# A change to a kernel

A Trainium2 kernel in raw Bass. Each change is traced through the code before it is run; then its result is given, and at the end why.

## The inputs

From the reference program:

~~~python
kernel_name = 'mk_seq_postln_d4_jaxref_r8_fd84b2'
~~~

The reference program's inputs, by name, type and shape:

~~~text
L0_attn_x: float32 [8, 256, 128]
L0_attn_phazor: float32 [128, 2]
L0_attn_phazor_init: float32 [128, 2]
L0_attn_last_conv_re: float32 [128]
L0_attn_last_conv_im: float32 [128]
L0_ffn_router_w: float32 [8, 128]
L0_ffn_w_gate: float32 [8, 256, 128]
L0_ffn_w_up: float32 [8, 256, 128]
L0_ffn_w_down: float32 [8, 128, 256]
L1_attn_wq: float32 [128, 128]
L1_attn_wk: float32 [128, 128]
L1_attn_wv: float32 [128, 128]
L1_attn_wo: float32 [128, 128]
L1_ffn_g1: float32 [128]
L1_ffn_g2: float32 [128]
L1_ffn_Wq: float32 [128, 128]
L1_ffn_Wkc: float32 [32, 128]
L1_ffn_Wvc: float32 [32, 128]
L1_ffn_Wo: float32 [128, 128]
L1_ffn_Wr: float32 [8, 128]
L1_ffn_expert_bias: float32 [8]
L1_ffn_sW1: float32 [128, 128]
L1_ffn_sW2: float32 [128, 128]
L1_ffn_sW3: float32 [128, 128]
L1_ffn_eW1: float32 [8, 128, 128]
L1_ffn_eW2: float32 [8, 128, 128]
L1_ffn_eW3: float32 [8, 128, 128]
L2_attn_Wq: float32 [128, 128]
L2_attn_bq: float32 [128]
L2_attn_Wk: float32 [128, 128]
L2_attn_bk: float32 [128]
L2_attn_Wv: float32 [128, 128]
L2_attn_bv: float32 [128]
L2_attn_Wo: float32 [128, 128]
L2_attn_bo: float32 [128]
L2_ffn_integration_weight: float32 [128]
L2_ffn_mu: float32 [128]
L2_ffn_router_w1: float32 [128, 32]
L2_ffn_router_b1: float32 [32]
L2_ffn_router_w2: float32 [32, 8]
L2_ffn_router_b2: float32 [8]
L2_ffn_halt_w1: float32 [128, 32]
L2_ffn_halt_b1: float32 [32]
L2_ffn_halt_w2: float32 [32, 1]
L2_ffn_halt_b2: float32 [1]
L2_ffn_expert_w1: float32 [8, 256, 64]
L2_ffn_expert_b1: float32 [8, 64]
L2_ffn_expert_w2: float32 [8, 64, 384]
L2_ffn_expert_b2: float32 [8, 384]
L2_ffn_shared_w1: float32 [256, 64]
L2_ffn_shared_b1: float32 [64]
L2_ffn_shared_w2: float32 [64, 384]
L2_ffn_shared_b2: float32 [384]
L2_ffn_shared_weight: float32 []
L2_ffn_refine_w1: float32 [128, 256]
L2_ffn_refine_b1: float32 [256]
L2_ffn_refine_w2: float32 [256, 128]
L2_ffn_refine_b2: float32 [128]
L3_attn_q_w: float32 [128, 128]
L3_attn_q_b: float32 [128]
L3_attn_k_w: float32 [128, 128]
L3_attn_k_b: float32 [128]
L3_attn_v_w: float32 [128, 128]
L3_attn_v_b: float32 [128]
L3_attn_pk_w: float32 [128, 128]
L3_attn_pk_b: float32 [128]
L3_attn_pv_w: float32 [128, 128]
L3_attn_pv_b: float32 [128]
L3_ffn_centroid: float32 [8, 128]
L3_ffn_Wg: float32 [8, 128, 342]
L3_ffn_bg: float32 [8, 342]
L3_ffn_W1: float32 [8, 128, 342]
L3_ffn_b1: float32 [8, 342]
L3_ffn_W2: float32 [8, 342, 128]
L3_ffn_b2: float32 [8, 128]
~~~

## The kernel

This version passes the check below. Parts that the changes do not touch are left out, as marked.

~~~python
from contextlib import ExitStack
import concourse.bass as bass
from concourse import mybir
ALU = mybir.AluOpType
ACT = mybir.ActivationFunctionType
F32 = mybir.dt.float32
BF16 = mybir.dt.bfloat16
U32 = mybir.dt.uint32
AX_X = mybir.AxisListType.X
D = 128
SEQ = 256
BATCH = 8
CHUNKS = 2
PER_CHUNK = 2
PASSES = BATCH // (CHUNKS * PER_CHUNK)
TOK = SEQ * PER_CHUNK
TILES = TOK // 128
# ... lines 18 to 25 left out
RING_H, RING_S = 8, 3
# ... lines 27 to 38 left out
W_DYN = dict(ro_w1=32, ro_w2=8, ha_w1=32, ha_w2=128, ex_w1=1024, ex_w2=1536, sh_w1=128, sh_w2=384,
# ... lines 40 to 48 left out
    def at(self, *event):
        return self.order[event]
def spread(ap, axis, n):
    dims = [list(x) for x in ap.ap]
    return bass.AP(ap.tensor, ap.offset, dims[:axis] + [[0, n]] + dims[axis:])
def build(nc, x_in, packs, out):
    with ExitStack() as ctx:
        def sb(name, shape, dt=F32):
            return ctx.enter_context(nc.sbuf_tensor(name, shape, dt))
# ... lines 58 to 62 left out
        CH = range(CHUNKS)
        B2 = range(PER_CHUNK)
# ... lines 65 to 67 left out
        def part(pack, name):
            at = 0
            for n, width in PACKS[pack].items():
                if n == name:
                    return w[pack][:, at:at + width]
                at += width
            raise KeyError(name)
        ident = part("const", "ident")
# ... lines 76 to 78 left out
        hid = sb("hid", [128, RING_H, TOK])
# ... lines 80 to 87 left out
        stats = sb("stats", [128, TILES, 6])
        mv = sb("mv", [128, TILES, 2])
        rstd = sb("rstd", [128, TILES])
        expo = sb("expo", [128, 3, 4])
        small = sb("small", [128, 14, 64])
# ... lines 93 to 101 stand in the diff
        def slot(i):
            return work[:, i, :]
# ... lines 104 to 116 left out
        filled = ctx.enter_context(nc.semaphore("psum_filled"))
# ... lines 118 to 139 left out
        resid = signal("resid", [(s, c) for s in ("C", "D1", "E", "F", "G") for c in CH])
        roped = signal("roped", [(c, n) for c in CH for n in ("q", "qs", "k", "ks")])
        rope_sum = signal("rope_sum", [(c, n) for c in CH for n in ("q", "k")])
        v_ready = signal("v_ready", [(s, c) for s in ("C", "D1") for c in CH])
        lat_qk = signal("lat_qk", [(c, n) for c in CH for n in ("q", "k")])
        units = [("C", c, u) for c in CH for u in range(4)] + [("D1", c, u) for c in CH for u in range(8)]
        masked = signal("masked", [u for u in units if u[0] == "C"])
        maxed = signal("maxed", units)
        probs = signal("probs", units)
        probs_t = signal("probs_t", units)
        attended = signal("attended", units)
        att_t = signal("att_t", [(s, c) for s in ("C", "D1") for c in CH])
        loc_qk = signal("loc_qk", [(c, n) for c in CH for n in ("q", "k")])
        loc_v = signal("loc_v", [(c, b) for c in CH for b in B2])
        lunits = [(c, b, j) for c in CH for b in B2 for j in range(4)]
        loc_masked = signal("loc_masked", lunits)
        loc_max = signal("loc_max", lunits)
        loc_shift = signal("loc_shift", lunits)
        loc_exp = signal("loc_exp", lunits)
        loc_inv = signal("loc_inv", lunits)
        loc_p = signal("loc_p", lunits)
        loc_pt = signal("loc_pt", lunits)
        loc_own = signal("loc_own", [(c, b, h) for c in CH for b in B2 for h in range(2)])
        loc_out = signal("loc_out", [(c, b, h) for c in CH for b in B2 for h in range(2)])
# ... lines 164 to 193 left out
        def bank(*key):
            return ps[fills[key] % BANKS]
        def full(*key):
            return fills[key] + 1
# ... lines 198 to 201 left out
        def tiles(ap):
            return ap.rearrange("p (t d) -> p t d", t=TILES)
        FFN = {
            "B": (8, 2, 128, "ffn0"),
            "D2": (9, 1, 128, "ffn1"),
# ... lines 207 to 213 stand in the diff
            return 8 + 5 * c
        def a_k(c):
            return 9 + 5 * c
        def a_v(c):
            return 10 + 5 * c
        def a_o(c):
# ... lines 220 to 226 stand in the diff
        def slot_weight(c, k):
# ... lines 228 to 242 left out
        def _(pe):
            readers = []
            def begin(key, *drained_by):
                n = len(readers)
                if n >= BANKS:
                    for s, e in readers[n - BANKS]:
                        pe.wait_ge(s.s, s.at(*e))
                fills[key] = n
                readers.append(drained_by)
                return ps[n % BANKS]
            def turned(key, src, *drained_by):
                bk = begin(key, *drained_by)
                for t in range(TILES):
                    last = nc.tensor.transpose(bk[:, t * 128:(t + 1) * 128], src(t), ident)
                last.then_inc(filled, 1)
            def chunk_turned(s, c, norm, src):
                pe.wait_ge(normed.s, normed.at(norm, c))
                turned((s, c, "xt"), lambda t: src[:, c, t, :], (xt_ready, (s, c)))
            def whole(key, lhsT, rhs, rows, *drained_by):
                bk = begin(key, *drained_by)
                nc.tensor.matmul(seqs(bk[0:rows, :]) if len(rhs.shape) == 3 else bk[0:rows, :], lhsT, rhs,
                                 start=True, stop=True).then_inc(filled, 1)
            def by_token(key, lhsT, rhs, cols, *drained_by):
                bk = begin(key, *drained_by)
# ... lines 267 to 271 left out
            def experts(s, c):
                n_e, nf, rows, pack = FFN[s]
# ... lines 274 to 286 left out
                pe.wait_ge(landed[pack], 16)
                for e in range(n_e):
                    for f in range(nf):
                        j = e * nf + f
                        whole((s, c, "gate", j), gate[:, j * rows:(j + 1) * rows], xtv(c), rows,
                              (silu, (s, c, j)))
                        whole((s, c, "up", j), up[:, j * rows:(j + 1) * rows], xtv(c), rows,
                              (hidden, (s, c, j)))
# ... lines 295 to 307 stand in the diff
                    if s == "C":
                        nc.tensor.matmul(bk[:, 0:128], q[r, b * 256:b * 256 + 128],
                                         k[r, b * 256:b * 256 + 128], start=True, stop=True)
                        last = nc.tensor.matmul(bk[:, 128:384], q[r, b * 256 + 128:b * 256 + 256],
                                                k[r, b * 256:b * 256 + 256], start=True, stop=True)
                    else:
                        for i in range(2):
                            last = nc.tensor.matmul(bk[:, i * 256:(i + 1) * 256],
# ... lines 316 to 332 stand in the diff
                    pe.wait_ge(probs_t.s, probs_t.at(s, c, u))
                    blocks = [(0, 0), (1, 0), (1, 1)] if s == "C" else [(0, 0), (0, 1), (1, 0), (1, 1)]
                    for i, (qt, key) in enumerate(blocks):
                        first = i == 0 or blocks[i - 1][0] != qt
                        end = i == len(blocks) - 1 or blocks[i + 1][0] != qt
# ... lines 338 to 369 stand in the diff
                    bk = begin(("E", c, "v", b), (loc_v, (c, b)))
                    for i in range(4):
                        for h in range(2):
                            last = nc.tensor.matmul(bk[64 * h:64 * h + 64, i * 128:(i + 1) * 128],
# ... lines 374 to 395 stand in the diff
                    for half in range(2):
                        bk = begin(("E", c, "av", b, half), (loc_own, (c, b, half)))
                        r = slice(64 * half, 64 * half + 64)
                        for j in range(4):
# ... lines 400 to 421 stand in the diff
                pe.wait_ge(ro_hid.s, ro_hid.at(c))
# ... lines 423 to 425 left out
                bk = begin(("F", c, "oht"), (oh_t, (c,)))
# ... lines 427 to 435 left out
            def dynamics_step(n, c):
# ... lines 437 to 439 left out
                for h in HN:
                    bk = begin(("F", n, c, h), (gelu, (n, c, h)))
                    rows = 32 if h == "halt" else 64 if h == "sh" else 128
# ... lines 443 to 493 left out
            def look_back(c):
# ... lines 495 to 502 left out
                by_token(("G", c, "v"), xt_tile(c), part(wt, "v"), 128, (look_v, (c, "v")))
# ... lines 504 to 527 left out
                av = look_e(c)
# ... lines 529 to 550 left out
            with pe.Fori(0, PASSES) as p:
# ... lines 552 to 563 left out
                for c in CH:
                    chunk_turned("C", c, "b", x)
                    pe.wait_ge(xt_ready.s, xt_ready.at("C", c))
                    pe.wait_ge(landed["att1"], 16)
# ... lines 568 to 581 stand in the diff
                    by_token(("D2", c, "logits"), xt_tile(c), part("lat", "router"), E8, (logits, ("D2", c)))
                    experts("D2", c)
                for c in CH:
# ... lines 585 to 591 stand in the diff
                    pe.wait_ge(landed["dyn"], 16)
# ... lines 593 to 622 left out
        def _(dve):
# ... lines 624 to 631 left out
            def step(ins):
                after(mark(ins))
# ... lines 634 to 644 left out
            dve.wait_ge(landed["cols"], 16)
# ... lines 646 to 688 left out
            def norm(n, c, src):
                for t in range(TILES):
                    last = V.bn_stats(stats[:, t, :], src(t))
                step(last)
                for t in range(TILES):
                    last = V.bn_aggr(mv[:, t, :], stats[:, t, :])
                last.then_inc(power_in.s, 1)
                dve.wait_ge(power_in.s, power_in.at(n, c))
                dve.wait_ge(power_out.s, power_out.at(n, c))
                for t in range(TILES):
                    last = V.tensor_scalar(x[:, c, t, :], src(t), mv[:, t, 0:1], rstd[:, t:t + 1],
                                           ALU.subtract, ALU.mult)
                last.then_inc(normed.s, 1)
                dve.wait_ge(normed.s, normed.at(n, c))
# ... lines 703 to 780 left out
                step(V.tensor_tensor(lg, lg, spread(part("rows", "e_bias"), 1, TILES), ALU.add))
# ... lines 782 to 817 left out
            def experts(s, c, router):
                n_e, nf, rows, pack = FFN[s]
# ... lines 820 to 835 left out
                for e in range(n_e):
# ... lines 837 to 851 left out
                    if e >= 1:
# ... lines 853 to 871 stand in the diff
                        V.tensor_reduce(nm[:, 0:1], sm[:, 0:128], AX_X, ALU.max, negate=True)
                        V.tensor_reduce(nm[:, 1:2], sm[:, 128:384], AX_X, ALU.max,
                                        negate=True).then_inc(maxed.s, 1)
                    else:
# ... lines 876 to 896 stand in the diff
                dve.wait_ge(resid.s, resid.at(s, c))
                if bias is not None:
# ... lines 899 to 927 stand in the diff
                        v = own.rearrange("p (i h q) -> p i h q", i=4, h=4)
                        V.tensor_tensor(v, bank("E", c, "av", b, half).rearrange("p (i h q) -> p i h q", i=4, h=4),
                                        spread(spread(part("const", "own_head"), 1, 4), 3, 32),
                                        ALU.mult).then_inc(loc_own.s, 1)
                        dve.wait_ge(loc_own.s, loc_own.at(c, b, half))
# ... lines 933 to 945 stand in the diff
                softmax_in("F", c, lg)
                top = top2(softmax_out("F", c))
                step(V.tensor_tensor(small1(S_M), top[:, :, 0], top[:, :, 1], ALU.add))
                step(V.reciprocal(small1(S_A), small1(S_M)))
# ... lines 950 to 1001 left out
            def look_back(c):
                prod = seqs(slot(G_PROD))
                for name, dst, bias, rows in (("v", tiles(slot(G_V)), "v_b", 128), ("vp", tiles(slot(G_VPREV))[0:32], "v_b", 32),
                                              ("pv", tiles(slot(G_PV)), "pv_b", 128)):
                    dve.wait_ge(filled, full("G", c, name))
                    V.tensor_tensor(dst, tiles(bank("G", c, name)[0:rows, :]),
                                    spread(part("rows", bias)[0:rows, :], 1, TILES), ALU.add).then_inc(look_v.s, 1)
# ... lines 1009 to 1028 left out
                V.tensor_scalar(small1(S_P), bank("G", c, "dot")[:, 0:TILES], scale, None,
                                ALU.mult).then_inc(look_dot.s, 1)
# ... lines 1031 to 1056 left out
                dve.wait_ge(filled, full("G", c, "av"))
                for t in range(TILES):
                    last = V.scalar_tensor_tensor(x[:, c, t, :], bank("G", c, "av")[:, t * 128:(t + 1) * 128],
                                                  small1(S_M)[:, t:t + 1], x[:, c, t, :], ALU.mult, ALU.add)
                last.then_inc(resid.s, 1)
                dve.wait_ge(resid.s, resid.at("G", c))
            with dve.Fori(0, PASSES) as p:
# ... lines 1064 to 1090 left out
                for c in CH:
                    q, k = seqs(slot(a_q(c))), seqs(slot(a_k(c)))
                    for name, dst, tab in (("q", slot(a_q(c)), "ropeC"), ("qs", slot(A_T1), "ropeS"),
                                           ("k", slot(a_k(c)), "ropeC"), ("ks", slot(A_T2), "ropeS")):
                        dve.wait_ge(filled, full("C", c, name))
                        if c == 1 and name in ("qs", "ks"):
# ... lines 1097 to 1108 stand in the diff
                    dve.wait_ge(resid.s, resid.at("D1", c))
                    rms("d2", c, lambda t: y[:, t, :])
                    step(V.tensor_tensor(x[:, c], x[:, c], y, ALU.add))
                for c in CH:
                    latent_router_a(c)
# ... lines 1114 to 1121 stand in the diff
                    if i == 0:
                        dynamics_pick(*nc_)
# ... lines 1124 to 1127 left out
                for c in CH:
                    dve.wait_ge(filled, full("F", c, "zt"))
                    V.scalar_tensor_tensor(x[:, c], x[:, c], 2.0, tiles(bank("F", c, "zt")[:]), ALU.mult,
                                           ALU.add).then_inc(resid.s, 1)
                    dve.wait_ge(resid.s, resid.at("F", c))
# ... lines 1133 to 1136 left out
                for c in CH:
# ... lines 1138 to 1140 left out
                    V.tensor_tensor(x[:, c], tiles(bank("H", c, "b2")[:]), x[:, c], ALU.add).then_inc(b2_in.s, 1)
# ... lines 1142 to 1145 left out
        def _(act):
            A = nc.scalar
            count = [0]
            def step(ins):
                ins.then_inc(act_step, 1)
                count[0] += 1
                act.wait_ge(act_step, count[0])
# ... lines 1153 to 1161 left out
            def turned(s, c, gain=None):
                act.wait_ge(filled, full(s, c, "xt"))
                src = seqs(bank(s, c, "xt")[:])
                if gain is None:
                    A.activation(xtv(c), src, ACT.Copy).then_inc(xt_ready.s, 1)
                else:
                    A.activation(xtv(c), src, ACT.Copy, scale=gain).then_inc(xt_ready.s, 1)
            def small_exp(s, c, cols):
                act.wait_ge(exp_in.s, exp_in.at(s, c))
                A.activation(small[:, 11, 0:cols], small[:, 10, 0:cols], ACT.Exp).then_inc(exp_out.s, 1)
            def experts(s, c, routers):
                n_e, nf, rows, pack = FFN[s]
                for j in range(n_e * nf):
# ... lines 1175 to 1177 left out
                    src, dst = bank(s, c, "gate", j)[0:rows, :], gate_act[0:rows, j % RING_S, :]
                    if s == "H":
                        A.activation(dst, src, ACT.Silu, bias=col("bg", j, rows)).then_inc(silu.s, 1)
                    else:
# ... lines 1182 to 1223 stand in the diff
                for h in range(4):
                    last = A.activation(q4[:, :, h, :], src, ACT.Identity, bias=cc(C_BQM + h),
                                        scale=part("const", "head_rows")[:, h:h + 1])
                last.then_inc(loc_qk.s, 1)
# ... lines 1228 to 1244 stand in the diff
                             bias=col("ro_b1", 0, 32)).then_inc(ro_hid.s, 1)
                small_exp("F", c, TILES * E8)
                act.wait_ge(filled, full("F", c, "oht"))
                A.copy(oht(c), seqs(bank("F", c, "oht")[0:32, :]))
                A.copy(ohb[:, c, :], bank("F", c, "oht")[0:32, :]).then_inc(oh_t.s, 1)
                for k in range(2):
                    act.wait_ge(filled, full("F", c, "wb", k))
                    A.activation(slot_weight(c, k), bank("F", c, "wb", k)[:], ACT.Copy,
                                 scale=cc(C_OMSW)).then_inc(slot_w.s, 1)
            def dynamics_hidden(n, c):
# ... lines 1255 to 1258 left out
                for h in HN:
                    act.wait_ge(filled, full("F", n, c, h))
                    rows, dst, bias = {"halt": (32, F_HALT, col("ha_b1", 0, 32)),
# ... lines 1262 to 1288 left out
            def refine(c):
# ... lines 1290 to 1294 left out
                A.activation(slot(F_REF + 3 * c + 2), bank("F", c, "refined")[:], ACT.Identity, bias=cc(C_RB2),
                             scale=col("iw")).then_inc(ref_out.s, 1)
            def look_back(c):
# ... lines 1298 to 1303 left out
                A.copy(pht[:, c, :, 1:1 + SEQ], seqs(bank("G", c, "ph")[:])).then_inc(look.s, 1)
# ... lines 1305 to 1312 left out
                A.activation(small[:, 11, 0:TILES], small[:, 10, 0:TILES], ACT.Exp).then_inc(look_exp.s, 1)
                act.wait_ge(filled, full("G", c, "own"))
                A.copy(slot(G_AT), bank("G", c, "own")[:]).then_inc(look_at.s, 1)
                act.wait_ge(filled, full("G", c, "prev"))
                A.copy(slot(G_APREV)[0:32, :], bank("G", c, "prev")[0:32, :]).then_inc(look_at.s, 1)
            with act.Fori(0, PASSES) as p:
                act.wait_ge(input_landed, 16 * CHUNKS * p + 16 * CHUNKS)
                act.sem_inc(pass_begun, 1)
                for c in CH:
                    turned("B", c)
                    experts("B", c, {1: ("B", 64)})
                for c in CH:
# ... lines 1325 to 1331 stand in the diff
                        act.wait_ge(filled, full("D1", c, name))
# ... lines 1333 to 1345 stand in the diff
                for i, nc_ in enumerate(its):
# ... lines 1347 to 1357 left out
                for c in CH:
                    turned("H", c)
                    experts("H", c, {2: ("H", 4)})
                    act.wait_ge(filled, full("H", c, "wt"))
                    A.copy(slot(H_WT + c)[0:E8, :], bank("H", c, "wt")[0:E8, :]).then_inc(we_t.s, 1)
                act.sem_inc(pass_done, 1)
        @block.gpsimd
        def _(pool):
            G = nc.gpsimd
# ... lines 1367 to 1377 left out
            def step(ins):
                ins.then_inc(pool_step, 1)
                count[0] += 1
                pool.wait_ge(pool_step, count[0])
            def power(n, c):
# ... lines 1383 to 1390 left out
                    step(G.tensor_scalar(rstd[:], rstd[:], RMS_EPS, 1.0, ALU.add, ALU.mult))
# ... lines 1392 to 1397 stand in the diff
                for c in CH:
                    G.tensor_tensor(seqs(slot(8 * c + 1)), xtv(c), spread(inject[:, 1, :], 1, 2),
# ... lines 1400 to 1402 left out
                    G.tensor_tensor(gr, gr, spread(turn[:, 0, 0:256], 1, 2), ALU.mult).then_inc(conv_cos.s, 1)
# ... lines 1404 to 1406 left out
                for c in CH:
# ... lines 1408 to 1429 stand in the diff
                        power(n, c)
                for c in CH:
# ... lines 1432 to 1435 left out
        def _(sp):
# ... lines 1437 to 1495 left out
    def f(name):
        return np.asarray(i[name])
# ... lines 1498 to 1509 left out
    cols = dict(
        ph_re=column(ph[:, 0]), ph_im=column(ph[:, 1]), pi_re=column(pi[:, 0]), pi_im=column(pi[:, 1]),
        lc_re=column(f("L0_attn_last_conv_re")), lc_im=column(f("L0_attn_last_conv_im")),
        g1=column(f("L1_ffn_g1")), g2=column(f("L1_ffn_g2")), bq=column(f("L2_attn_bq")),
        bk=column(f("L2_attn_bk")), q_b=column(f("L3_attn_q_b")), k_b=column(f("L3_attn_k_b")),
        pk_b=column(f("L3_attn_pk_b")), mu=column(f(g + "mu")), iw=column(f(g + "integration_weight")),
# ... lines 1516 to 1520 left out
    rows = dict(bv=across(f("L2_attn_bv")), bo=across(f("L2_attn_bo")), e_bias=across(f("L1_ffn_expert_bias")),
                ro_b2=across(f(g + "router_b2")), v_b=across(f("L3_attn_v_b")), pv_b=across(f("L3_attn_pv_b")),
                centroid=f("L3_ffn_centroid").T)
# ... lines 1524 to 1535 left out
    att2 = dict(q=f("L2_attn_Wq"), k=f("L2_attn_Wk"), v=f("L2_attn_Wv"), o=f("L2_attn_Wo"))
# ... lines 1537 to 1553 left out
    return dict(cols=cols, const=const, stage=const, rows=rows, ffn0=ffn0, att1=att1, lat=lat, ffn1=ffn1, att2=att2,
                dyn=dyn, att3=att3, ffn3=ffn3)
# ... lines 1556 to 1564 left out
    for pack, parts in pack_inputs(inputs).items():
# ... lines 1566 to 1574 left out
~~~

## The check

Each version is built for the chip and then run in the instruction-level simulator with its race detector on. The run must end, and the outputs must be finite and agree with the reference within bounds. A version can fail by a data race, a semaphore race, a deadlock, NaN or inf, wrong values, a read of memory that it has not written, or a refusal by the build. The simulator fills memory that was never written with NaN and refuses most reads of bytes that still belong to an earlier tile. The race detector takes semaphore waits and drains, with what follows from them, as order. Queue order serves between TensorE's matmuls and transposes, except in the row-tile case below; on another engine it does not order a compute instruction's write after an earlier compute instruction's read, whatever the distance. It also counts as data races, when nothing orders them, two engines on one PSUM bank and 32-partition quadrant, reads included; two matmuls from different row tiles of one tiling mode into one bank and quadrant; and two Pool instructions in which different Q7 cores both read or both write the same 16 partitions, the cores being counted from each operand's start partition. A wait on an engine's compute instruction covers its earlier compute instructions. Most reads of SBUF or PSUM bytes last written under another tensor's name are refused, padding included.

## Change 1, to the kernel above

~~~diff
--- before.py
+++ after.py
@@ -93,9 +93,9 @@
         idx = sb("idx", [128, TILES, E8], U32)
         oh = sb("oh", [128, TILES, 4, E8])
         dense = sb("dense", [128, CHUNKS, TILES, E8])
-        rowsum = sb("rowsum", [128, 4, 2])
-        negmax = sb("negmax", [128, 4, 2])
-        lsm = sb("lsm", [128, 4, 2, 8])
+        rowsum = sb("rowsum", [128, 8, 2])
+        negmax = sb("negmax", [128, 8, 2])
+        lsm = sb("lsm", [128, 8, 2, 8])
         ohb = sb("ohb", [32, CHUNKS, TOK], BF16)
         slot_b = sb("slot_b", [32, 8 * 128], BF16)
         ps = [ctx.enter_context(nc.psum_tensor(f"bank{i}", [128, TOK], F32)) for i in range(BANKS)]
@@ -207,7 +207,7 @@
             "H": (8, 3, M3, "ffn3"),
         }
         ATT = {"C": (2, 64, "att1"), "D1": (4, 32, "lat")}
-        A_S, A_P, A_PT = (0, 1), (2, 3), (4, 5)
+        A_S, A_P, A_PT = (0, 1, 20), (2, 3, 21), (4, 5, 22)
         A_T1, A_T2 = 6, 7
         A_Y = 18
         def a_q(c):
@@ -220,7 +220,10 @@
             return 11 + 5 * c
         def a_ot(c):
             return 12 + 5 * c
-        L_S, L_PT, L_Q, L_V, L_O, L_OWN = 0, 4, 8, 16, 20, 22
+        L_S, L_Q, L_V, L_O, L_OWN = 0, 8, 16, 20, 22
+        batches = [(c, b) for c in CH for b in B2]
+        def local_slot(c, b, j):
+            return lunits.index((c, b, j)) % 8
         def local_q(c):
             return work[:, L_Q + 4 * c:L_Q + 4 * c + 4, :].rearrange("p s (n q) -> p (s n) q", q=128)
         F_EX, F_SH, F_HALT, F_CTRL, F_VEL, F_HS, F_XM, F_REF = 2, 6, 7, 8, 20, 22, 23, 2
@@ -295,13 +298,18 @@
                     if e >= 1:
                         down_product(e - 1)
                 down_product(n_e - 1)
-            def attention(s, c):
+            def attention(s):
                 heads, hd, pack = ATT[s]
-                q, k, v, o = (slot(f(c)) for f in (a_q, a_k, a_v, a_o))
-                vt = v[:, 0:TILES * heads * hd // (4 if s == "D1" else 1)].rearrange("p (t d) -> p t d", t=TILES)
-                n_u = PER_CHUNK * heads
-                def scores(u):
+                todo = [u[1:] for u in units if u[0] == s]
+                def scores(c, u):
                     b, h = divmod(u, heads)
+                    q, k = slot(a_q(c)), slot(a_k(c))
+                    if u == 0:
+                        pe.wait_ge(v_ready.s, v_ready.at(s, c))
+                        if s == "C":
+                            pe.wait_ge(rope_sum.s, rope_sum.at(c, "k"))
+                        else:
+                            pe.wait_ge(lat_qk.s, lat_qk.at(c, "k"))
                     r = slice(h * hd, (h + 1) * hd)
                     drained = (masked, (s, c, u)) if s == "C" else (probs, (s, c, u))
                     bk = begin((s, c, "score", u), drained)
@@ -316,17 +324,19 @@
                                                     q[r, b * 256 + i * 128:b * 256 + i * 128 + 128],
                                                     k[r, b * 256:b * 256 + 256], start=True, stop=True)
                     last.then_inc(filled, 1)
-                def turn_probs(u):
-                    n = units.index((s, c, u)) % 2
+                def turn_probs(c, u):
+                    n = units.index((s, c, u)) % 3
                     bk = begin((s, c, "pt", u), (probs_t, (s, c, u)))
                     pe.wait_ge(probs.s, probs.at(s, c, u))
                     for i in range(3 if s == "C" else 4):
                         last = nc.tensor.transpose(bk[:, i * 128:(i + 1) * 128],
                                                    slot(A_P[n])[:, i * 128:(i + 1) * 128], ident)
                     last.then_inc(filled, 1)
-                def values(u):
+                def values(c, u):
                     b, h = divmod(u, heads)
-                    n = units.index((s, c, u)) % 2
+                    n = units.index((s, c, u)) % 3
+                    v = slot(a_v(c))
+                    vt = v[:, 0:TILES * heads * hd // (4 if s == "D1" else 1)].rearrange("p (t d) -> p t d", t=TILES)
                     pt = slot(A_PT[n])
                     vc = slice(h * hd, (h + 1) * hd) if s == "C" else slice(0, 32)
                     bk = begin((s, c, "av", u), (attended, (s, c, u)))
@@ -338,32 +348,29 @@
                         last = nc.tensor.matmul(bk[:, qt * hd:(qt + 1) * hd], pt[:, i * 128:(i + 1) * 128],
                                                 vt[:, 2 * b + key, vc], start=first, stop=end)
                     last.then_inc(filled, 1)
-                pe.wait_ge(v_ready.s, v_ready.at(s, c))
-                if s == "C":
-                    pe.wait_ge(rope_sum.s, rope_sum.at(c, "k"))
-                else:
-                    pe.wait_ge(lat_qk.s, lat_qk.at(c, "k"))
-                scores(0)
-                for u in range(n_u):
-                    if u + 1 < n_u:
-                        scores(u + 1)
-                    turn_probs(u)
-                    if u >= 1:
-                        values(u - 1)
-                values(n_u - 1)
-                pe.wait_ge(attended.s, attended.at(s, c, n_u - 1))
-                ov = tiles(o)
-                turned((s, c, "ot"), lambda t: ov[:, t, :], (att_t, (s, c)))
-                ot = slot(a_ot(c))
-                bk = begin((s, c, "proj"), (resid, (s, c)))
-                pe.wait_ge(att_t.s, att_t.at(s, c))
-                for t in range(TILES):
-                    last = nc.tensor.matmul(bk[:, t * 128:(t + 1) * 128], ot[:, t * 128:(t + 1) * 128],
-                                            part(pack, "o"), start=True, stop=True)
-                last.then_inc(filled, 1)
-            def local_attention(c):
+                scores(*todo[0])
+                scores(*todo[1])
+                for i, cu in enumerate(todo):
+                    if i + 2 < len(todo):
+                        scores(*todo[i + 2])
+                    turn_probs(*cu)
+                    if i >= 1:
+                        values(*todo[i - 1])
+                values(*todo[-1])
+                for c in CH:
+                    ov = tiles(slot(a_o(c)))
+                    pe.wait_ge(attended.s, attended.at(s, c, PER_CHUNK * heads - 1))
+                    turned((s, c, "ot"), lambda t: ov[:, t, :], (att_t, (s, c)))
+                for c in CH:
+                    ot = slot(a_ot(c))
+                    bk = begin((s, c, "proj"), (resid, (s, c)))
+                    pe.wait_ge(att_t.s, att_t.at(s, c))
+                    for t in range(TILES):
+                        last = nc.tensor.matmul(bk[:, t * 128:(t + 1) * 128], ot[:, t * 128:(t + 1) * 128],
+                                                part(pack, "o"), start=True, stop=True)
+                    last.then_inc(filled, 1)
+            def local_projections(c):
                 wt = "att2"
-                q4 = local_q(c)
                 whole(("E", c, "q"), part(wt, "q"), xtv(c), 128, (loc_qk, (c, "q")))
                 whole(("E", c, "k"), part(wt, "k"), xtv(c), 128, (loc_qk, (c, "k")))
                 for b in B2:
@@ -374,22 +381,24 @@
                                                     xt[:, c, b, 64 * i + 32 * h:64 * i + 32 * h + 64],
                                                     part(wt, "v"), start=True, stop=True)
                     last.then_inc(filled, 1)
-                pe.wait_ge(loc_qk.s, loc_qk.at(c, "k"))
-                def scores(b, j):
+            def local_attention():
+                def scores(c, b, j):
                     bk = begin(("E", c, "score", b, j), (loc_masked, (c, b, j)))
+                    q4 = local_q(c)
+                    pe.wait_ge(loc_qk.s, loc_qk.at(c, "k"))
                     r = slice(32 * j, 32 * j + 32)
                     for n in range(8):
                         last = nc.tensor.matmul(bk[:, n * 64:(n + 1) * 64], q4[r, 8 * b + n, :],
                                                 kt[r, c, b, 32 * n:32 * n + 64], start=True, stop=True)
                     last.then_inc(filled, 1)
-                def turn_probs(b, j):
+                def turn_probs(c, b, j):
                     bk = begin(("E", c, "pt", b, j), (loc_pt, (c, b, j)))
                     pe.wait_ge(loc_p.s, loc_p.at(c, b, j))
                     for i in range(4):
                         last = nc.tensor.transpose(bk[:, i * 128:(i + 1) * 128],
-                                                   slot(L_S + j)[:, i * 128:(i + 1) * 128], ident)
+                                                   slot(L_S + local_slot(c, b, j))[:, i * 128:(i + 1) * 128], ident)
                     last.then_inc(filled, 1)
-                def values(b):
+                def values(c, b):
                     vw = tiles(slot(L_V + 2 * c + b))
                     pe.wait_ge(loc_pt.s, loc_pt.at(c, b, 3))
                     pe.wait_ge(loc_v.s, loc_v.at(c, b))
@@ -400,22 +409,29 @@
                             for i in range(4):
                                 last = nc.tensor.matmul(bk[32 * j:32 * j + 32, i * 128:(i + 1) * 128],
                                                         vw[r, i, 32 * j:32 * j + 32],
-                                                        slot(L_PT + j)[r, i * 128:(i + 1) * 128],
+                                                        hid[r, local_slot(c, b, j), i * 128:(i + 1) * 128],
                                                         start=True, stop=True)
                         last.then_inc(filled, 1)
-                for b in B2:
+                def projection(c):
+                    ot = slot(L_O + c)
+                    bk = begin(("E", c, "proj"), (resid, ("E", c)))
+                    pe.wait_ge(loc_out.s, loc_out.at(c, 1, 1))
+                    for t in range(TILES):
+                        last = nc.tensor.matmul(bk[:, t * 128:(t + 1) * 128], ot[:, t * 128:(t + 1) * 128],
+                                                part("att2", "o"), start=True, stop=True)
+                    last.then_inc(filled, 1)
+                for j in range(4):
+                    scores(*batches[0], j)
+                for i, cb in enumerate(batches):
+                    for j in range(4 if i + 1 < len(batches) else 0):
+                        scores(*batches[i + 1], j)
+                    if i >= 1:
+                        values(*batches[i - 1])
                     for j in range(4):
-                        scores(b, j)
-                    for j in range(4):
-                        turn_probs(b, j)
-                    values(b)
-                ot = slot(L_O + c)
-                bk = begin(("E", c, "proj"), (resid, ("E", c)))
-                pe.wait_ge(loc_out.s, loc_out.at(c, 1, 1))
-                for t in range(TILES):
-                    last = nc.tensor.matmul(bk[:, t * 128:(t + 1) * 128], ot[:, t * 128:(t + 1) * 128],
-                                            part(wt, "o"), start=True, stop=True)
-                last.then_inc(filled, 1)
+                        turn_probs(*cb, j)
+                projection(0)
+                values(*batches[-1])
+                projection(1)
             def dynamics_router(c):
                 whole(("F", c, "ro"), part("dyn", "ro_w1"), xtv(c), 32, (ro_hid, (c,)))
                 rh = hid[:, c, :]
@@ -568,14 +584,14 @@
                     for name in ("q", "qs", "k", "ks"):
                         whole(("C", c, name), part("att1", name), xtv(c), 128, (roped, (c, name)))
                     by_token(("C", c, "v"), xt_tile(c), part("att1", "v"), 128, (v_ready, ("C", c)))
-                    attention("C", c)
+                attention("C")
                 for c in CH:
                     chunk_turned("D1", c, "d1", nx)
                     pe.wait_ge(xt_ready.s, xt_ready.at("D1", c))
                     for name in ("q", "k"):
                         whole(("D1", c, name), part("lat", name), xtv(c), 128, (lat_qk, (c, name)))
                     by_token(("D1", c, "v"), xt_tile(c), part("lat", "v"), 32, (v_ready, ("D1", c)))
-                    attention("D1", c)
+                attention("D1")
                 for c in CH:
                     chunk_turned("D2", c, "d2", nx)
                     pe.wait_ge(xt_ready.s, xt_ready.at("D2", c))
@@ -585,7 +601,8 @@
                     chunk_turned("E", c, "d", x)
                     pe.wait_ge(xt_ready.s, xt_ready.at("E", c))
                     pe.wait_ge(landed["att2"], 16)
-                    local_attention(c)
+                    local_projections(c)
+                local_attention()
                 for c in CH:
                     chunk_turned("F", c, "e", x)
                     pe.wait_ge(xt_ready.s, xt_ready.at("F", c))
@@ -853,19 +870,19 @@
                         add_expert(e - 1)
                 add_expert(n_e - 1)
                 dve.wait_ge(mixed.s, mixed.at(s, c, n_e - 1))
-            def attention(s, c):
+            def attention(s):
                 heads, hd, pack = ATT[s]
-                n_u = PER_CHUNK * heads
+                todo = [u[1:] for u in units if u[0] == s]
                 scale = 1.0 if s == "C" else float(1.0 / hd ** 0.5)
-                def maxima(u):
+                def maxima(c, u):
                     n = units.index((s, c, u))
                     bk = bank(s, c, "score", u)
                     dve.wait_ge(filled, full(s, c, "score", u))
-                    nm = negmax[:, n % 4, :]
+                    nm = negmax[:, n % 8, :]
                     if s == "C":
-                        sm = slot(A_S[n % 2])
-                        if n >= 2:
-                            dve.wait_ge(probs.s, probs.at(*units[n - 2]))
+                        sm = slot(A_S[n % 3])
+                        if n >= 3:
+                            dve.wait_ge(probs.s, probs.at(*units[n - 3]))
                         V.tensor_tensor(sm[:, 0:384], bk[:, 0:384], part("const", "causal"),
                                         ALU.add).then_inc(masked.s, 1)
                         dve.wait_ge(masked.s, masked.at(s, c, u))
@@ -876,21 +893,21 @@
                         step(V.tensor_reduce(nm, bk[:].rearrange("p (i k) -> p i k", i=2), AX_X, ALU.max,
                                              negate=True))
                         V.tensor_scalar(nm, nm, scale, None, ALU.mult).then_inc(maxed.s, 1)
-                def normalise(u):
+                def normalise(c, u):
                     n = units.index((s, c, u))
                     b, h = divmod(u, heads)
                     dve.wait_ge(probs.s, probs.at(s, c, u))
-                    step(V.reciprocal(rowsum[:, n % 4, :], rowsum[:, n % 4, :]))
+                    step(V.reciprocal(rowsum[:, n % 8, :], rowsum[:, n % 8, :]))
                     dve.wait_ge(filled, full(s, c, "av", u))
                     o = tiles(slot(a_o(c)))[:, 2 * b:2 * b + 2, h * hd:(h + 1) * hd]
                     V.tensor_tensor(o, bank(s, c, "av", u)[:, 0:2 * hd].rearrange("p (i d) -> p i d", i=2),
-                                    spread(rowsum[:, n % 4, :], 2, hd), ALU.mult).then_inc(attended.s, 1)
-                for u in range(n_u):
-                    maxima(u)
-                    if u >= 2:
-                        normalise(u - 2)
-                normalise(n_u - 2)
-                normalise(n_u - 1)
+                                    spread(rowsum[:, n % 8, :], 2, hd), ALU.mult).then_inc(attended.s, 1)
+                for i, cu in enumerate(todo):
+                    maxima(*cu)
+                    if i >= 3:
+                        normalise(*todo[i - 3])
+                for cu in todo[-3:]:
+                    normalise(*cu)
             def add_projection(s, c, bias=None):
                 dve.wait_ge(filled, full(s, c, "proj"))
                 V.tensor_tensor(x[:, c], tiles(bank(s, c, "proj")[:]), x[:, c], ALU.add).then_inc(resid.s, 1)
@@ -899,29 +916,31 @@
                     step(V.tensor_tensor(x[:, c], x[:, c], spread(bias, 1, TILES), ALU.add))
             def x_tiles(c):
                 return lambda t: x[:, c, t, :]
-            def local_attention(c):
+            def local_values(c):
                 for b in B2:
                     dve.wait_ge(filled, full("E", c, "v", b))
                     V.tensor_tensor(tiles(slot(L_V + 2 * c + b)), tiles(bank("E", c, "v", b)[:]),
                                     spread(part("rows", "bv"), 1, 4), ALU.add).then_inc(loc_v.s, 1)
+            def local_attention():
                 def maxima(u):
                     i = lunits.index(u)
-                    s8 = slot(L_S + u[2])
+                    s8 = slot(L_S + i % 8)
                     dve.wait_ge(filled, full("E", c, "score", *u[1:]))
-                    if i >= 4:
-                        q = lunits[i - 4]
+                    if i >= 8:
+                        q = lunits[i - 8]
                         dve.wait_ge(filled, full("E", q[0], "pt", *q[1:]))
                     V.scalar_tensor_tensor(s8, bank("E", c, "score", *u[1:])[:], float(1.0 / 8 ** 0.5),
                                            part("const", "window"), ALU.mult, ALU.add).then_inc(loc_masked.s, 1)
                     dve.wait_ge(loc_masked.s, loc_masked.at(*u))
-                    V.tensor_reduce(lsm[:, u[2], 0, :], s8.rearrange("p (n k) -> p n k", n=8), AX_X,
+                    V.tensor_reduce(lsm[:, i % 8, 0, :], s8.rearrange("p (n k) -> p n k", n=8), AX_X,
                                     ALU.max).then_inc(loc_max.s, 1)
                 def sums(u):
+                    i = lunits.index(u) % 8
                     dve.wait_ge(loc_exp.s, loc_exp.at(*u))
-                    step(V.tensor_reduce(lsm[:, u[2], 1, :], slot(L_S + u[2]).rearrange("p (n k) -> p n k", n=8),
+                    step(V.tensor_reduce(lsm[:, i, 1, :], slot(L_S + i).rearrange("p (n k) -> p n k", n=8),
                                          AX_X, ALU.add))
-                    V.reciprocal(lsm[:, u[2], 1, :], lsm[:, u[2], 1, :]).then_inc(loc_inv.s, 1)
-                def gather(b):
+                    V.reciprocal(lsm[:, i, 1, :], lsm[:, i, 1, :]).then_inc(loc_inv.s, 1)
+                def gather(c, b):
                     own, o = slot(L_OWN), slot(L_O + c).rearrange("p (b i h q) -> p b i h q", b=2, i=4, h=2)
                     for half in range(2):
                         dve.wait_ge(filled, full("E", c, "av", b, half))
@@ -933,13 +952,21 @@
                         V.tensor_reduce(o[:, b, :, half, :], v.rearrange("p i h q -> p i q h"), AX_X,
                                         ALU.add).then_inc(loc_out.s, 1)
                         dve.wait_ge(loc_out.s, loc_out.at(c, b, half))
-                for b in B2:
+                def finish(c):
+                    add_projection("E", c, part("rows", "bo"))
+                    norm("e", c, x_tiles(c))
+                for j in range(4):
+                    maxima((*batches[0], j))
+                for i, cb in enumerate(batches):
+                    for j in range(4 if i + 1 < len(batches) else 0):
+                        maxima((*batches[i + 1], j))
                     for j in range(4):
-                        maxima((c, b, j))
-                    for j in range(4):
-                        sums((c, b, j))
-                    gather(b)
-                add_projection("E", c, part("rows", "bo"))
+                        sums((*cb, j))
+                    if i >= 1:
+                        gather(*batches[i - 1])
+                finish(0)
+                gather(*batches[-1])
+                finish(1)
             def dynamics_router(c):
                 lg = read_logits("F", c)
                 step(V.tensor_tensor(lg, lg, spread(part("rows", "ro_b2"), 1, TILES), ALU.add))
@@ -1097,12 +1124,13 @@
                             dve.wait_ge(rope_sum.s, rope_sum.at(0, name[0]))
                         V.tensor_tensor(seqs(dst), seqs(bank("C", c, name)[:]),
                                         spread(part("const", tab), 1, 2), ALU.mult).then_inc(roped.s, 1)
-                    attention("C", c)
+                attention("C")
+                for c in CH:
                     add_projection("C", c)
                     norm("c", c, x_tiles(c))
                     rms("d1", c, x_tiles(c))
-                for c in CH:
-                    attention("D1", c)
+                attention("D1")
+                for c in CH:
                     y = tiles(slot(A_Y + c))
                     dve.wait_ge(filled, full("D1", c, "proj"))
                     V.tensor_tensor(y, tiles(bank("D1", c, "proj")[:]), x[:, c], ALU.add).then_inc(resid.s, 1)
@@ -1114,8 +1142,8 @@
                     experts("D2", c, {1: latent_router_b, 2: latent_router_c})
                     norm("d", c, x_tiles(c))
                 for c in CH:
-                    local_attention(c)
-                    norm("e", c, x_tiles(c))
+                    local_values(c)
+                local_attention()
                 for c in CH:
                     dynamics_router(c)
                 for i, nc_ in enumerate(its):
@@ -1182,42 +1210,44 @@
                         A.activation(dst, src, ACT.Silu).then_inc(silu.s, 1)
                     if j in routers:
                         small_exp(routers[j][0], c, routers[j][1])
-            def attention(s, c):
+            def attention(s):
                 heads, hd, pack = ATT[s]
-                n_u = PER_CHUNK * heads
-                def exponentials(u):
+                todo = [u[1:] for u in units if u[0] == s]
+                def exponentials(c, u):
                     n = units.index((s, c, u))
                     act.wait_ge(maxed.s, maxed.at(s, c, u))
-                    if n >= 2:
-                        q = units[n - 2]
+                    if n >= 3:
+                        q = units[n - 3]
                         act.wait_ge(filled, full(q[0], q[1], "pt", q[2]))
-                    if n >= 4:
-                        act.wait_ge(attended.s, attended.at(*units[n - 4]))
-                    pr, nm, rs = slot(A_P[n % 2]), negmax[:, n % 4, :], rowsum[:, n % 4, :]
+                    if n >= 8:
+                        act.wait_ge(attended.s, attended.at(*units[n - 8]))
+                    pr, nm, rs = slot(A_P[n % 3]), negmax[:, n % 8, :], rowsum[:, n % 8, :]
                     if s == "C":
-                        src, cuts, scale = slot(A_S[n % 2]), ((0, 128), (128, 384)), 1.0
+                        src, cuts, scale = slot(A_S[n % 3]), ((0, 128), (128, 384)), 1.0
                     else:
                         src, cuts, scale = bank(s, c, "score", u), ((0, 256), (256, 512)), float(hd ** -0.5)
                     for i, (lo, hi) in enumerate(cuts):
                         last = A.activation(pr[:, lo:hi], src[:, lo:hi], ACT.Exp, bias=nm[:, i:i + 1], scale=scale,
                                             accum_out=rs[:, i:i + 1])
                     last.then_inc(probs.s, 1)
-                def turned_probs(u):
+                def turned_probs(c, u):
                     n = units.index((s, c, u))
                     act.wait_ge(filled, full(s, c, "pt", u))
-                    if n >= 2:
-                        q = units[n - 2]
+                    if n >= 3:
+                        q = units[n - 3]
                         act.wait_ge(filled, full(q[0], q[1], "av", q[2]))
                     cols = 384 if s == "C" else 512
-                    A.copy(slot(A_PT[n % 2])[:, 0:cols], bank(s, c, "pt", u)[:, 0:cols]).then_inc(probs_t.s, 1)
-                exponentials(0)
-                for u in range(n_u):
-                    if u + 1 < n_u:
-                        exponentials(u + 1)
-                    turned_probs(u)
-                act.wait_ge(filled, full(s, c, "ot"))
-                A.copy(slot(a_ot(c)), bank(s, c, "ot")[:]).then_inc(att_t.s, 1)
-            def local_attention(c):
+                    A.copy(slot(A_PT[n % 3])[:, 0:cols], bank(s, c, "pt", u)[:, 0:cols]).then_inc(probs_t.s, 1)
+                exponentials(*todo[0])
+                exponentials(*todo[1])
+                for i, cu in enumerate(todo):
+                    if i + 2 < len(todo):
+                        exponentials(*todo[i + 2])
+                    turned_probs(*cu)
+                for c in CH:
+                    act.wait_ge(filled, full(s, c, "ot"))
+                    A.copy(slot(a_ot(c)), bank(s, c, "ot")[:]).then_inc(att_t.s, 1)
+            def local_projections(c):
                 q4 = local_q(c).rearrange("p n (h q) -> p n h q", h=4)
                 act.wait_ge(filled, full("E", c, "q"))
                 src = bank("E", c, "q")[:].rearrange("p (n q) -> p n q", q=32)
@@ -1228,17 +1258,21 @@
                 act.wait_ge(filled, full("E", c, "k"))
                 A.activation(kt[:, c, :, PAD:PAD + SEQ], seqs(bank("E", c, "k")[:]), ACT.Identity,
                              bias=col("bk")).then_inc(loc_qk.s, 1)
-                for b in B2:
+            def local_attention():
+                def exponentials(c, b):
                     for j in range(4):
+                        s8 = slot(L_S + local_slot(c, b, j))
                         act.wait_ge(loc_shift.s, loc_shift.at(c, b, j))
-                        A.activation(slot(L_S + j), slot(L_S + j), ACT.Exp).then_inc(loc_exp.s, 1)
+                        A.activation(s8, s8, ACT.Exp).then_inc(loc_exp.s, 1)
+                exponentials(*batches[0])
+                for i, (c, b) in enumerate(batches):
+                    if i + 1 < len(batches):
+                        exponentials(*batches[i + 1])
                     for j in range(4):
                         act.wait_ge(filled, full("E", c, "pt", b, j))
-                        i = lunits.index((c, b, j))
-                        if i >= 4:
-                            pc, pb, _ = lunits[i - 4]
-                            act.wait_ge(filled, full("E", pc, "av", pb, 1))
-                        A.copy(slot(L_PT + j), bank("E", c, "pt", b, j)[:]).then_inc(loc_pt.s, 1)
+                        if i >= 2:
+                            act.wait_ge(filled, full("E", batches[i - 2][0], "av", batches[i - 2][1], 1))
+                        A.copy(hid[:, local_slot(c, b, j), :], bank("E", c, "pt", b, j)[:]).then_inc(loc_pt.s, 1)
             def dynamics_router(c):
                 act.wait_ge(filled, full("F", c, "ro"))
                 A.activation(hid[0:32, c, :], bank("F", c, "ro")[0:32, :], ACT.Gelu,
@@ -1325,7 +1359,7 @@
                     turned("C", c)
                     act.wait_ge(filled, full("C", c, "v"))
                     A.copy(slot(a_v(c)), bank("C", c, "v")[:]).then_inc(v_ready.s, 1)
-                    attention("C", c)
+                attention("C")
                 for c in CH:
                     turned("D1", c, col("g1"))
                     for name, dst in (("q", a_q(c)), ("k", a_k(c))):
@@ -1333,13 +1367,14 @@
                         A.copy(slot(dst), bank("D1", c, name)[:]).then_inc(lat_qk.s, 1)
                     act.wait_ge(filled, full("D1", c, "v"))
                     A.copy(slot(a_v(c))[:, 0:128], bank("D1", c, "v")[:, 0:128]).then_inc(v_ready.s, 1)
-                    attention("D1", c)
+                attention("D1")
                 for c in CH:
                     turned("D2", c, col("g2"))
                     experts("D2", c, {0: ("D2", 32), 1: ("D2w", 4)})
                 for c in CH:
                     turned("E", c)
-                    local_attention(c)
+                    local_projections(c)
+                local_attention()
                 for c in CH:
                     turned("F", c)
                     dynamics_router(c)
@@ -1392,6 +1427,22 @@
                 else:
                     step(G.tensor_scalar(rstd[:], mv[:, :, 1], LN_EPS, 1.0, ALU.add, ALU.mult))
                 G.tensor_tensor(rstd[:], rstd[:], expo[:, 0, :], ALU.pow).then_inc(power_out.s, 1)
+            def local_attention():
+                def scaled(c, b, row, sem, at, op, done):
+                    for j in range(4):
+                        i = local_slot(c, b, j)
+                        v = slot(L_S + i).rearrange("p (n k) -> p n k", n=8)
+                        pool.wait_ge(sem, at(c, b, j))
+                        G.tensor_tensor(v, v, spread(lsm[:, i, row, :], 2, 64), op).then_inc(done, 1)
+                def shift(c, b):
+                    scaled(c, b, 0, loc_max.s, loc_max.at, ALU.subtract, loc_shift.s)
+                def divide(c, b):
+                    scaled(c, b, 1, loc_inv.s, loc_inv.at, ALU.mult, loc_p.s)
+                shift(*batches[0])
+                for i, cb in enumerate(batches):
+                    if i + 1 < len(batches):
+                        shift(*batches[i + 1])
+                    divide(*cb)
             with pool.Fori(0, PASSES) as p:
                 pool.wait_ge(input_landed, 16 * CHUNKS * p + 16 * CHUNKS)
                 pool.sem_inc(pass_begun, 1)
@@ -1408,22 +1459,14 @@
                     for name, dst, t in (("q", a_q(c), A_T1), ("k", a_k(c), A_T2)):
                         pool.wait_ge(roped.s, roped.at(c, name + "s"))
                         G.tensor_tensor(slot(dst), slot(dst), slot(t), ALU.add).then_inc(rope_sum.s, 1)
+                for c in CH:
                     power("c", c)
                     power("d1", c)
                 for n in ("d2", "d"):
                     for c in CH:
                         power(n, c)
-                for c in CH:
-                    for b in B2:
-                        for j in range(4):
-                            pool.wait_ge(loc_max.s, loc_max.at(c, b, j))
-                            v = slot(L_S + j).rearrange("p (n k) -> p n k", n=8)
-                            G.tensor_tensor(v, v, spread(lsm[:, j, 0, :], 2, 64),
-                                            ALU.subtract).then_inc(loc_shift.s, 1)
-                        for j in range(4):
-                            pool.wait_ge(loc_inv.s, loc_inv.at(c, b, j))
-                            v = slot(L_S + j).rearrange("p (n k) -> p n k", n=8)
-                            G.tensor_tensor(v, v, spread(lsm[:, j, 1, :], 2, 64), ALU.mult).then_inc(loc_p.s, 1)
+                local_attention()
+                for c in CH:
                     power("e", c)
                 for n in ("f", "g"):
                     for c in CH:
~~~

### Trace

1. The hunks, in order.
- Tables: `rowsum`, `negmax`, `lsm` go from 4 to 8 entries.
- Slots: `A_S`, `A_P`, `A_PT` gain work slots 20, 21, 22. `L_PT` goes; `batches` and `local_slot` (index % 8) arrive.
- PE `attention(s)`: both chunks in one stream, scores two units ahead, then both `ot`, then both `proj`.
- PE local: split into `local_projections(c)` and one `local_attention()`. Probabilities' transposes are read from `hid`.
- PE main: calls moved out of the chunk loops.
- DVE attention: `% 3` and `% 8` slots, `normalise` three behind.
- DVE local: `local_values`, maxima one batch ahead, `gather` one behind, `finish`.
- DVE main, ACT attention, ACT local, ACT main: same restructuring; transposes copied to `hid`.
- Pool: rope sums before powers; `shift` one batch ahead of `divide`.

2. Space and names. Growth is 32+32+256 = 320 bytes per partition, too small to sum. `F_XM = 23` already indexes `work`, so slots 20 to 22 exist. `a_q..a_ot` take 8 to 17 and `A_Y` 18 and 19, so the new slots overlap nothing shown in C or D1. `batches` uses `CH` and `B2`, and `local_slot` uses `lunits`, all defined earlier. Whether an unseen line keeps phase B data in slots 20 to 22 is not shown.

3. Is semaphore order still the declared order? `resid`: C0, C1, D1 0, D1 1, E0, E1 through `finish(0)`, `finish(1)`. `roped`, `rope_sum`, `lat_qk`, `loc_qk` and `loc_v` are chunk-major and `v_ready` is C0, C1, D1 0, D1 1, as the loops issue them. `todo` keeps `units` order and `batches` keeps `lunits` order. Powers remain c0, d1 0, c1, d1 1, matching DVE's `norm`/`rms` loop. All match.

4. C attention, PE banks. One bank holds 512 fp32, and the Trainium skill's PSUM page gives eight banks per partition; taking BANKS = 8 (its line is left out), number the fills from 0: s0 s1 s2 pt0 | s3=4 pt1=5 av0=6 | s4=7 pt2=8 av1=9 | ... s7=16 pt5 av4 | pt6=19 av5=20 | pt7=21 av6=22 | av7=23 | ot0=24 ot1=25 proj0=26 proj1=27. In the middle, s(i+2) waits on pt(i-3), pt(i) on av(i-4), av(i-1) on s(i). The last is met, since `turn_probs(i)` already waited `probs(i)`. At the end, pt7 waits on s6 masked, av7 on `attended` 3, proj0 on `attended` 4. DVE runs `normalise(3)` at index 6. None points forward.

5. Can the lookahead of two lock the engines? ACT at trip i runs exp(i+2) before `turned_probs(i)`. It needs `maxed`(i+2), pt(i-1) and, from n = 8, `attended`(n-8). DVE reaches maxima(i+2) after normalise(i-2), which needs av(i-2). PE issued that in trip i-1, on probs_t(i-2), which ACT made in trip i-2. First trip: exp2 needs score 2, which PE issues before pt0. DVE normalise(0) follows maxima(3); score 3 needs only pt0 before it, and av0 needs probs 1 and probs_t 0. Last trip: no exp, only `turned_probs(7)`. D1 has the same shape with 16 units. No cycle.

6. Reuse of the three-deep slots. DVE writes `A_S[n % 3]` after `probs`(n-3), which covers ACT's read and, through `maxed`, DVE's own reductions. ACT writes `A_P[n % 3]` after pt(n-3), and `A_PT[n % 3]` after av(n-3). At n = 8, the first D1 unit, the predecessor is n = 5 in C; `fills` holds its key.

7. Does anything order `negmax` in D1, where maxima has no `probs` wait? At n = 16 (i = 8), entry 0 was read by exp of n = 8. Trip i = 7 ran `normalise(todo[4])`, waiting for `probs` of n = 12. For n = 8 to 15 the old readers are C units, complete before the projections. `rowsum` is rewritten by ACT after `act.wait_ge(attended.s, attended.at(*units[n - 8]))`, behind DVE's last read.

8. Rope temporaries are shared by chunks. DVE's c = 1 writes to slots 6 and 7 wait for `rope_sum.at(0, name[0])`. Pool now does the four sums with no power between, chunk 0's first, so that wait is met. PE waits `rope_sum.at(c, "k")` at u == 0 for each chunk, and `v_ready` with it.

9. E banks. Chunk projections are 0 to 9 (xt,q,k,v,v twice), s b0 10-13, s b1 14-17, pt b0 18-21, s b2 22-25, av b0 26-27, pt b1 28-31, s b3 32-35, av b1 36-37, pt b2 38-41, av b2 42-43, pt b3 44-47, proj0 48, av b3 49-50, proj1 51. Waits eight back: 10 on loc_qk(0,k); 13 on xt_ready(E,1); 18 on masked b0; 26 on loc_pt b0; 30 on masked b2; 34 on loc_own b0; 44 on loc_own b1; 48 on loc_pt b2 j2; 50 on loc_own b2; 51 likewise.

10. Against DVE: maxima b0, b1, sums b0; maxima b2, sums b1, gather b0; maxima b3, sums b2, gather b1; sums b3, gather b2, finish 0, gather b3, finish 1. Fill 34 needs gather b0, which needs fills 26-27 and sums b1. Fill 44 needs gather b1, ahead of sums b3. proj0 needs loc_out(0,1,1), gather b1. Fill 50 needs gather b2, before `finish(0)`. Finish 0 waits only for fill 48 and Pool's power e, after divide b3, whose sums precede. No cycle.

11. Against ACT and Pool: divide b0 sits behind shift b1, whose maxima precede sums b0. ACT's exp b1 sits before the pt b0 copies and needs only shift b1. In trip 2, copies of pt b2 wait av b0; in trip 3, pt b3 waits av b1. Both are already issued by PE. Met.

12. Reuse in E. Unit 8 rewrites slot 0 after the fill of pt(unit 0), which followed `loc_p`; that covers Pool's two in-place operations and both `lsm` reads. DVE's own reduce in `sums` is stepped before `loc_inv`. The single slot `L_OWN` is guarded by the `loc_out` wait after each half. `L_O + c` is per chunk.

13. Who held work slots 4 to 7 and `hid` before? Slots 4 and 5 were read by PE in D1, slots 6 and 7 by Pool; DVE waited for later fills, which carry both. `hid` was read by D2's down products on PE. ACT writes it only after an E pt fill, later on the same PE queue. The rewrite by batch i of slots (4i..4i+3) % 8 waits `av` half 1 of batch i-2, after half 0's reads. In F, ACT writes `hid[0:32, c]` after F's `ro` fill, behind every E product.

14. Operand legality: `hid` is fp32, 128 partitions, SBUF, full-width copies `[128, 512]`, and `hid[r, slot, ...]` starts at partition 0 or 64 like `vw[r]`. The two halves of a batch have banks of their own, so their row tiles do not share one; where a bank is reused, `begin` first waits for the readers of the fill eight back. Pool's operands all start at partition 0 in SBUF, so each core keeps its own 16 partitions.

15. Weighing. No fault is found. The riskiest new access is the transposes' home in `hid`, closed by `act.wait_ge(filled, full("E", batches[i - 2][0], "av", batches[i - 2][1], 1))`; next is `negmax` in D1, closed by `dve.wait_ge(probs.s, probs.at(s, c, u))` in the earlier `normalise`. What remains is the unseen use of slots 20 to 22. The forecast is a pass.

Verdict before the run: it passes the check (chance of passing: 90 in 100).

### Result

The version deadlocked.

~~~text
DeadlockException: Deadlock detected!
simulate(): machine quiescent with 41 timeline(s) still parked — deadlock:
  core 0 I-1207: parked on SemWait { wait: SyncWait { sync_type: semaphore, id: 150, ant_name: Some("loc_masked"), wait_mode: sem_ge_imm, wait_value: Some(1), wait_reg: None }, receive_overhead_ns: 12 }
  core 0 I-3709: parked on SemWait { wait: SyncWait { sync_type: semaphore, id: 122, ant_name: Some("psum_filled"), wait_mode: sem_ge_imm, wait_value: Some(267), wait_reg: None }, receive_overhead_ns: 7 }
  core 0 I-5339: parked on SemWait { wait: SyncWait { sync_type: semaphore, id: 152, ant_name: Some("loc_shift"), wait_mode: sem_ge_imm, wait_value: Some(1), wait_reg: None }, receive_overhead_ns: 8 }
[cut]
~~~

## Trying a fix

The message, cut after three entries, parks one engine on `loc_masked` 1, one on `psum_filled` 267, one on `loc_shift` 1. Change 1 removed parameter `c` from DVE `local_attention`, but its `maxima(u)` still uses `full("E", c, "score", *u[1:])` and the matching `bank`. That `c` is the outer loop variable, left at 1 by `local_values`. So unit (0, 0, 0) waits for chunk 1's score, E fill 22 counted from 0. PE stops at fill 18, which reuses fill 10's bank and needs `loc_masked` 1. ACT then lacks the first `loc_shift`. The base of 267 rests on left-out lines; it is likely this wait. Both uses must take the chunk from `u[0]`, as the sums and slots already follow `u`. The other printed helpers receive their chunk.

~~~diff
--- before.py
+++ after.py
@@ -926,9 +926,9 @@
                     i = lunits.index(u)
                     s8 = slot(L_S + i % 8)
-                    dve.wait_ge(filled, full("E", c, "score", *u[1:]))
+                    dve.wait_ge(filled, full("E", u[0], "score", *u[1:]))
                     if i >= 8:
                         q = lunits[i - 8]
                         dve.wait_ge(filled, full("E", q[0], "pt", *q[1:]))
-                    V.scalar_tensor_tensor(s8, bank("E", c, "score", *u[1:])[:], float(1.0 / 8 ** 0.5),
+                    V.scalar_tensor_tensor(s8, bank("E", u[0], "score", *u[1:])[:], float(1.0 / 8 ** 0.5),
                                            part("const", "window"), ALU.mult, ALU.add).then_inc(loc_masked.s, 1)
                     dve.wait_ge(loc_masked.s, loc_masked.at(*u))
~~~

The first `maxima` now waits for E fill 10, which PE issues before it stops at fill 18, so `loc_masked` advances and Pool and ACT follow. Each unit reads its own chunk's bank, keeping values and bank reuse matched. No semaphore count or space changes. The later E fills show no backward wait when recounted. Hidden risks are races in the `hid` and work slot reuse, or left-out uses of slots 20 to 22 in the second pass; a pass is the likelier outcome. Chance of passing: 90 in 100.

The patched version passed the check.

The pass confirms that the two `maxima` lines held the only fault this check finds, and the patched version was not run on a chip. It cures the fault: wait and bank read now use the unit's own chunk, the lookahead stays whole and no order is added. No run tested the `bank` line alone. The value 1 of `c` is left by the main loop `for c in CH:` that calls `local_values(c)`, not by `local_values`, whose `c` is its own parameter. The fill at which PE stops also rests on the left-out `BANKS` line, which the cause does not say.

## Why change 1 failed

The deciding rule is Python's name lookup: a nested function takes a name that its enclosing function no longer binds from the nearest outer scope that does bind it, at the value it holds when the call runs. The rule is applied here to the printed code. Before the change the lines were protected because `maxima((c, b, j))` was called inside `local_attention(c)`, so `c` equalled `u[0]`. A chip would be handed the same unsatisfiable waits and would hang; not run there.

The trace in hindsight. Step 10 went wrong, and the "Met." of step 11, whose engine orders are read correctly, rests on it. Step 10 ordered DVE as "maxima b0, b1, sums b0" and concluded "No cycle" by assuming that each `maxima` waits for its own unit's score. The keys in the wait and in the bank read were never evaluated. Step 12 likewise checked the reuse of the slot without the bank read beside it.

The printed code was enough: the new header has no parameter, `maxima` takes `u`, and a context line still says `c`. With that key evaluated, step 9's own numbers give the deadlock. Step 15's "No fault is found" falls with this. The bank arithmetic of steps 4 and 9 recounts correctly.

To carry over. When a change removes a parameter from a function with nested helpers, resolve each remaining use of that name, unchanged context lines included. A loop variable of an outer scope can supply its last value silently, so evaluate the semaphore and bank keys for the first unit.
